# A change to a kernel

A Trainium2 kernel in raw Bass. Each change is traced through the code before it is run; then its result is given, and at the end why.

## The inputs

From the reference program:

~~~python
kernel_name = 'mk_cond_seq_d1_seqx_r8_09b598'
~~~

The reference program's inputs, by name, type and shape:

~~~text
x: float32 [128, 32, 128]
itok_B_6_14: int32 [128]
L0_cond_ln_g: float32 [128]
L0_cond_ln_b: float32 [128]
L0_cond_subj_emb: float32 [32, 64]
L0_cond_hyp_w1: float32 [64, 128]
L0_cond_hyp_b1: float32 [128]
L0_cond_hyp_w2: float32 [128, 128]
L0_cond_hyp_b2: float32 [128]
L0_cond_sty_w1: float32 [128, 64]
L0_cond_sty_b1: float32 [64]
L0_cond_sty_w2: float32 [64, 256]
L0_cond_sty_b2: float32 [256]
L0_cond_router_w: float32 [128, 8]
L0_cond_exp_w1: float32 [8, 128, 512]
L0_cond_exp_b1: float32 [8, 512]
L0_cond_exp_w2: float32 [8, 512, 128]
L0_cond_exp_b2: float32 [8, 128]
~~~

## The kernel

This version passes the check below.

~~~python
import concourse.bass as bass
from concourse import mybir
from contextlib import ExitStack
B, T, D = 128, 32, 128
E, FF = 8, 512
SE, SH, S2 = 64, 128, 64
P = 128
FC = FF // P
TOPK = 2
PHASE_T = 8
PHASES = T // PHASE_T
FIRST_PHASE = (0, 1, PHASES)
GROUPS = len(FIRST_PHASE) - 1
T0 = [p * PHASE_T for p in FIRST_PHASE]
LOAD_T = 8
CHUNK = 4
NCH = T // CHUNK
ROW = D + 2
TILES_BY = [TOPK * B * PHASE_T * (p + 1) // P - (E - 1) for p in range(PHASES)]
TILES_BY[-1] += 2 * (E - 1)
NT = TILES_BY[-1]
REGION = T * B + P
ZEROS_AT = E * REGION
TABLE_ROWS = ZEROS_AT + (E - 1) * P
AHEAD = 40
SPREAD = 22
H_AHEAD = 3
MEAN_PE, VAR_PE = 5, 5
NOWHERE = 1 << 20
RING = 12
EPS_LN, EPS_IN, EPS_SP = 1e-5, 1e-8, 1e-8
BIG = 1e30
def later(i, n):
    return i >= n if isinstance(i, int) else True
def is_tile(i):
    return 0 <= i < NT if isinstance(i, int) else True
def each_tile(eng, n_tiles, step):
    for k in range(RING):
        step(0, k)
    with eng.Fori(1, NT // RING, 1) as turn:
        for k in range(RING):
            step(turn, k)
    for i in range(NT // RING * RING, n_tiles):
        step(i // RING, i % RING)
def conditional_moe_kernel(nc, x, ids, ln_g, ln_b, subj_emb, hyp_w1, hyp_b1, hyp_w2, hyp_b2,
                           sty_w1, sty_b1, sty_w2, sty_b2, router_w, exp_w1, exp_b1, exp_w2, exp_b2, out):
    fp32, i32 = mybir.dt.float32, mybir.dt.int32
    ALU, ACT, AX = mybir.AluOpType, mybir.ActivationFunctionType, mybir.AxisListType
    ctx = ExitStack()
    with ctx:
        def sb(name, shape, dt=fp32):
            return ctx.enter_context(nc.sbuf_tensor(name, shape, dt))
        def sem(name):
            return ctx.enter_context(nc.semaphore(name))
        rows = nc.dram_tensor("rows", [TABLE_ROWS, ROW], fp32, kind="Internal").ap()
        results = nc.dram_tensor("results", [TOPK * B * T, D], fp32, kind="Internal").ap()
        X = sb("X", [P, T, D])
        Z = sb("Z", [P, T, D])
        Q = sb("Q", [P, T, D])
        H = sb("H", [P, T, ROW])
        W1 = sb("W1", [P, E * FF])
        W2 = sb("W2", [P, E * FC * D])
        b1raw = sb("b1raw", [E * FC, P])
        B1 = sb("B1", [P, E * FC])
        B2 = sb("B2", [P, E * D])
        ident = sb("ident", [P, P])
        lower = sb("lower", [P, P])
        ones = sb("ones", [P, (T - PHASE_T) * E])
        filling = sb("filling", [P, ROW])
        idx = sb("idx", [P, 1], i32)
        se = sb("se", [P, SE])
        seT = sb("seT", [SE, P])
        hyp1T = sb("hyp1T", [SH, P])
        hyp2T = sb("hyp2T", [SH, P])
        sty1T = sb("sty1T", [S2, P])
        w_hyp1 = sb("w_hyp1", [SE, SH])
        w_hyp2 = sb("w_hyp2", [SH, SH])
        w_sty1 = sb("w_sty1", [SH, S2])
        w_sty2 = sb("w_sty2", [S2, 2 * D])
        b_hyp1 = sb("b_hyp1", [SH, 1])
        b_hyp2 = sb("b_hyp2", [SH, 1])
        b_sty1 = sb("b_sty1", [S2, 1])
        b_sty2 = sb("b_sty2", [1, 2 * D])
        w_router = sb("w_router", [D, E])
        gB = sb("gB", [P, D])
        bB = sb("bB", [P, D])
        stats = sb("stats", [P, T, 6])
        st = sb("st", [P, 6, T])
        gam = sb("gam", [P, 4, D])
        co = sb("co", [P, 10, D])
        mk = sb("mk", [P, TOPK, T * E])
        rt = sb("rt", [P, 6, T * E])
        rs = sb("rs", [P, 12, T])
        gate = sb("gate", [P, TOPK, T])
        tie = sb("tie", [P, E])
        tie_i = sb("tie_i", [P, E], i32)
        both = sb("both", [P, E * T])
        scan = sb("scan", [P, GROUPS + E * T])
        cnt = sb("cnt", [P, 4, PHASES * E])
        first = sb("first", [P, PHASES * E])
        first_i = sb("first_i", [P, PHASES * E], i32)
        come = sb("come", [P, PHASES + 1, E])
        place = sb("place", [P, TOPK, T], i32)
        whole_i = sb("whole_i", [P, 2, PHASES, E], i32)
        whole = sb("whole", [P, PHASES + 1, E])
        seg = sb("seg", [P, 3, PHASES * E])
        seg_end = sb("seg_end", [P, PHASES * E + 1])
        jump = sb("jump", [P, PHASES * E + 1])
        next_expert = sb("next_expert", [P, PHASES * E])
        passed = sb("passed", [P, PHASES * E])
        steps_by = sb("steps_by", [P, 2, PHASES * E])
        tile_no = sb("tile_no", [P, 2])
        at = sb("at", [P, 1])
        at_i = sb("at_i", [P, 1], i32)
        fill_f = sb("fill_f", [1, E])
        row_of = sb("row_of", [1, NT], i32)
        bias_of = sb("bias_of", [1, NT], i32)
        expert_of = sb("expert_of", [1, NT], i32)
        fill_at = sb("fill_at", [1, E], i32)
        tile_in = sb("tile_in", [P, RING, ROW])
        hT = sb("hT", [P, 2, P])
        w1_tile = sb("w1_tile", [P, 2, FF])
        w2_tile = sb("w2_tile", [P, 4, FC * D])
        hid = sb("hid", [P, 2, FC, P])
        y = sb("y", [P, RING, D])
        ps = ctx.enter_context(nc.psum_tensor("ps", [P, 8, 512], fp32))
        pSeT, pHyp1, pHyp2, pSty1 = ps[0:SE, 0, 0:P], ps[0:SH, 0, P:2 * P], ps[0:SH, 0, 2 * P:3 * P], ps[0:S2, 0, 3 * P:4 * P]
        pSty = ps[:, 1, 0:2 * D]
        pMean, pVar = ps[:, 2, :], ps[:, 3, :]
        pLogit = [ps[:, bank, 2 * D:2 * D + T * E] for bank in (2, 1)]
        pCount = ps[:, 0, 0:2 * PHASES * E]
        pList = ps[0:1, 0, 256:256 + 2 * NT]
        pHT = [ps[:, 4 + n, :] for n in range(4)]
        pHid = [ps[:, 2 * n:2 * n + 2, 0:2 * P].rearrange("p b (c r) -> p b c r", r=P) for n in range(2)]
        pB1 = ps[:, 0, P:P + E * FC]
        pTile, pY = [ps[:, 4 + n, 0:P] for n in range(2)], [ps[:, 6 + n, 0:D] for n in range(2)]
        x_in = [sem(f"x_in{c}") for c in range(T // LOAD_T)]
        ids_in, se_in, style_in, norm_in = sem("ids_in"), sem("se_in"), sem("style_in"), sem("norm_in")
        w1_in, w2_in, b1_in, b2_in = sem("w1_in"), sem("w2_in"), sem("b1_in"), sem("b2_in")
        ident_ready, consts = sem("ident_ready"), sem("consts")
        pool_step, dve_step, act_step = sem("pool_step"), sem("dve_step"), sem("act_step")
        seT_ps, seT_sb, hyp1_ps, hyp1_sb, hyp2_ps, hyp2_sb, sty1_ps, sty1_sb, sty_ps = (
            sem(n) for n in ("seT_ps", "seT_sb", "hyp1_ps", "hyp1_sb", "hyp2_ps", "hyp2_sb", "sty1_ps", "sty1_sb", "sty_ps"))
        gamma_ln = sem("gamma_ln")
        var_ready, sd_ready, rsd_ready, z_ready, z_act, mean_ps = (
            sem(n) for n in ("var_ready", "sd_ready", "rsd_ready", "z_ready", "z_act", "mean_ps"))
        zc_ready, sq_ready, var_ps, vt_ready, sdt_ready = (
            sem(n) for n in ("zc_ready", "sq_ready", "var_ps", "vt_ready", "sdt_ready"))
        h_ready, hT_ps, hT_sb, logit_ps = sem("h_ready"), sem("hT_ps"), sem("hT_sb"), sem("logit_ps")
        d_ready, exp_ready, runs_ready, count_ps = sem("d_ready"), sem("exp_ready"), sem("runs_ready"), sem("count_ps")
        second_ready = sem("second_ready")
        place_ready, gate_ready, fill_ready, list_ready, list_ps, tiles_ready = (
            sem(n) for n in ("place_ready", "gate_ready", "fill_ready", "list_ready", "list_ps", "tiles_ready"))
        b1_ps, b1_sb = sem("b1_ps"), sem("b1_sb")
        sent = [[sem(f"sent{c}_{k}") for k in range(TOPK)] for c in range(NCH)]
        filled = sem("filled")
        loaded = [sem(f"loaded{n}") for n in range(RING)]
        returned = [sem(f"returned{n}") for n in range(RING)]
        to_return = sem("to_return")
        tile_ps, tile_sb, hid_ps, hid_sb, y_ps, y_sum, y_sb = (
            sem(n) for n in ("tile_ps", "tile_sb", "hid_ps", "hid_sb", "y_ps", "y_sum", "y_sb"))
        w2_ready = sem("w2_ready")
        to_bias = sem("to_bias")
        back_in = [[sem(f"back{c}_{k}") for k in range(TOPK)] for c in range(NCH)]
        out_ready, out_done = (
            sem(n) for n in ("out_ready", "out_done"))
        block = ctx.enter_context(nc.Block())
        def tiles_left(n):
            return 16 * n
        chunks_of = [range(T0[g] // CHUNK, T0[g + 1] // CHUNK) for g in range(GROUPS)]
        res = results.rearrange("(k b t) d -> k b t d", k=TOPK, b=B)
        @block.sync
        def _(sp):
            for c in range(T // LOAD_T):
                t = slice(c * LOAD_T, (c + 1) * LOAD_T)
                sp.dma_start(X[:, t, :], x[:, t, :]).then_inc(x_in[c], 16)
            sp.wait_ge(style_in, 16 * 8)
            sp.wait_ge(se_in, 16)
            sp.dma_start(W1[:, :].rearrange("d (e f) -> d e f", e=E), exp_w1.rearrange("e d f -> d e f")).then_inc(w1_in, 16)
            sp.dma_start(b1raw[:, :], exp_b1.rearrange("e (c p) -> (e c) p", p=P)).then_inc(b1_in, 16)
            sp.dma_start(B2[:, :], exp_b2.rearrange("(a e) d -> a (e d)", a=1).to_broadcast([P, E * D])).then_inc(b2_in, 16)
            sp.dma_start(W2[:, :].rearrange("p (n d) -> p n d", d=D), exp_w2.rearrange("e (c p) d -> p (e c) d", p=P)).then_inc(w2_in, 16)
            sp.wait_ge(consts, 1)
            sp.dma_start(rows[ZEROS_AT:TABLE_ROWS, :].rearrange("(n p) w -> p n w", p=P),
                         filling[:, :].rearrange("p (a w) -> p a w", a=1).to_broadcast([P, E - 1, ROW])).then_inc(filled, 16)
            def fill():
                sp.wait_ge(fill_ready, 1)
                for e in range(E):
                    r = sp.value_load(fill_at[0:1, e:e + 1], min_val=0, max_val=TABLE_ROWS - P)
                    sp.dma_start(rows[bass.ds(r, P), :], filling[:, :]).then_inc(filled, 16)
            def load(turn, k):
                i = turn * RING + k
                r = sp.value_load(row_of[0:1, bass.ds(i, 1)], min_val=0, max_val=TABLE_ROWS - P)
                if later(turn, 1):
                    sp.wait_ge(returned[k], tiles_left(turn))
                sp.dma_start(tile_in[:, k, :], rows[bass.ds(r, P), :]).then_inc(loaded[k], 16)
            def loads(first, last):
                lo, hi = max(-(-first // RING), 1), last // RING
                for i in range(first, min(lo * RING, last)):
                    load(i // RING, i % RING)
                if hi > lo:
                    with sp.Fori(lo, hi, 1) as turn:
                        for k in range(RING):
                            load(turn, k)
                for i in range(max(hi, lo) * RING, last):
                    load(i // RING, i % RING)
            for p in range(PHASES):
                sp.wait_ge(tiles_ready, 1 if p < FIRST_PHASE[1] else 2)
                for c in range(p * PHASE_T // CHUNK, (p + 1) * PHASE_T // CHUNK):
                    for k in range(TOPK):
                        sp.wait_ge(sent[c][k], 16 * CHUNK)
                if p == PHASES - 1:
                    sp.wait_ge(filled, 16 * (E + 1))
                loads(TILES_BY[p - 1] if p else 0, TILES_BY[p])
                if p == 0:
                    fill()
            for n in range(RING):
                sp.wait_ge(returned[n], tiles_left(len(range(n, NT, RING))))
            for c in range(NCH):
                t = slice(c * CHUNK, (c + 1) * CHUNK)
                sp.dma_start(Z[:, t, :], res[0][:, t, :]).then_inc(back_in[c][0], 16)
                sp.dma_start(Q[:, t, :], res[1][:, t, :]).then_inc(back_in[c][1], 16)
            for c in range(NCH):
                t = slice(c * CHUNK, (c + 1) * CHUNK)
                sp.wait_ge(out_ready, c + 1)
                sp.dma_start(out[:, t, :], X[:, t, :]).then_inc(out_done, 16)
            sp.wait_ge(out_done, 16 * NCH)
        @block.gpsimd
        def _(pool):
            steps = [0]
            def settle(ins):
                steps[0] += 1
                ins.then_inc(pool_step, 1)
                pool.wait_ge(pool_step, steps[0])
            settle(pool.memset(ident[:, :], 0.0))
            pool.affine_select(out=ident[:, :], in_=ident[:, :], compare_op=ALU.not_equal, fill=1.0,
                               base=0, pattern=[[-1, P]], channel_multiplier=1).then_inc(ident_ready, 1)
            pool.memset(ones[:, :], 1.0).then_inc(ident_ready, 1)
            pool.wait_ge(ids_in, 16)
            pool.indirect_dma_start(out=se[:, :], out_offset=None, in_=subj_emb[:, :],
                                    in_offset=bass.IndirectOffsetOnAxis(ap=idx[:, 0:1], axis=0)).then_inc(se_in, 16)
            pool.memset(lower[:, :], 1.0)
            pool.memset(scan[:, :], 0.0)
            settle(pool.memset(filling[:, :], 0.0))
            pool.iota(filling[:, D + 1:D + 2].bitcast(i32), [[0, 1]], base=NOWHERE, channel_multiplier=0)
            pool.affine_select(out=lower[:, :], in_=lower[:, :], compare_op=ALU.is_gt, fill=0.0,
                               base=0, pattern=[[1, P]], channel_multiplier=-1)
            pool.iota(at_i[:, :], [[0, 1]], base=0, channel_multiplier=P)
            pool.iota(first_i[:, :], [[0, PHASES], [REGION, E]], base=-1, channel_multiplier=0)
            pool.memset(come[:, :, :], 0.0)
            pool.memset(whole[:, :, :], 0.0)
            pool.memset(seg_end[:, :], 0.0)
            pool.memset(next_expert[:, :], 1.0)
            settle(pool.memset(passed[:, :], 0.0))
            for p in range(PHASES):
                pool.memset(next_expert[:, p * E + E - 1:p * E + E], float(1 - E) if p < PHASES - 1 else 0.0)
            settle(pool.iota(tie_i[:, :], [[-1, E]], base=E, channel_multiplier=0))
            pool.tensor_copy(at[:, :], at_i[:, :])
            pool.tensor_copy(first[:, :], first_i[:, :])
            pool.tensor_copy(tie[:, :], tie_i[:, :]).then_inc(consts, 1)
            settle(pool.iota(H[:, :, D + 1:D + 2].bitcast(i32), [[1, T], [0, 1]], base=0, channel_multiplier=T))
            def send(t, k):
                pool.indirect_dma_start(out=rows[:, :], out_offset=bass.IndirectOffsetOnAxis(ap=place[:, k, t:t + 1], axis=0),
                                        in_=H[:, t, :], in_offset=None).then_inc(sent[t // CHUNK][k], 16)
            def turn_over(c):
                pool.wait_ge(sent[c][0], 16 * CHUNK)
                t = slice(c * CHUNK, (c + 1) * CHUNK)
                pool.iota(H[:, t, D + 1:D + 2].bitcast(i32), [[1, CHUNK], [0, 1]], base=B * T + c * CHUNK, channel_multiplier=T)
                settle(pool.tensor_copy(H[:, t, D:D + 1], gate[:, 1, t].rearrange("p (t a) -> p t a", a=1)))
            def sends(which):
                for s in which:
                    p, r = divmod(s, TOPK * PHASE_T)
                    k, t = r // PHASE_T, p * PHASE_T + r % PHASE_T
                    if r == 0 and p in FIRST_PHASE:
                        g = FIRST_PHASE.index(p)
                        pool.wait_ge(h_ready, T0[g + 1] // CHUNK)
                        pool.wait_ge(place_ready, 2 * g + 2)
                        pool.wait_ge(gate_ready, g + 1)
                    if k == 1 and t % CHUNK == 0:
                        turn_over(t // CHUNK)
                    send(t, k)
            limit = pool.to_reg(TOPK * B * T - 1)
            def give_back(turn, k):
                i = turn * RING + k
                pool.wait_ge(y_sb, i + 1)
                if not isinstance(i, int):
                    pool.sem_inc(to_return, 1)
                pool.indirect_dma_start(out=results[:, :],
                                        out_offset=bass.IndirectOffsetOnAxis(ap=tile_in[:, k, D + 1:D + 2].bitcast(i32), axis=0),
                                        in_=y[:, k, :], in_offset=None,
                                        bounds_check=limit, oob_is_err=False).then_inc(returned[k], 16)
            sends(range(AHEAD))
            left = TOPK * T - AHEAD
            looped = -(-SPREAD // RING)
            for i in range(looped * RING):
                give_back(i // RING, i % RING)
                done, now = (left * min(a, SPREAD) // SPREAD for a in (i, i + 1))
                sends(range(AHEAD + done, AHEAD + now))
            with pool.Fori(looped, NT // RING, 1) as turn:
                for k in range(RING):
                    give_back(turn, k)
            for i in range(NT // RING * RING, NT):
                give_back(i // RING, i % RING)
        @block.scalar
        def _(act):
            act.dma_start(idx[:, :], ids.rearrange("(b a) -> b a", a=1)).then_inc(ids_in, 16)
            act.dma_start(w_hyp1[:, :], hyp_w1).then_inc(style_in, 16)
            act.dma_start(w_hyp2[:, :], hyp_w2).then_inc(style_in, 16)
            act.dma_start(w_sty1[:, :], sty_w1).then_inc(style_in, 16)
            act.dma_start(w_sty2[:, :], sty_w2).then_inc(style_in, 16)
            act.dma_start(b_hyp1[:, :], hyp_b1.rearrange("(b a) -> b a", a=1)).then_inc(style_in, 16)
            act.dma_start(b_hyp2[:, :], hyp_b2.rearrange("(b a) -> b a", a=1)).then_inc(style_in, 16)
            act.dma_start(b_sty1[:, :], sty_b1.rearrange("(b a) -> b a", a=1)).then_inc(style_in, 16)
            act.dma_start(b_sty2[:, :], sty_b2.rearrange("(a b) -> a b", a=1)).then_inc(style_in, 16)
            act.dma_start(w_router[:, :], router_w).then_inc(norm_in, 16)
            act.dma_start(gB[:, :], ln_g.rearrange("(a b) -> a b", a=1).to_broadcast([P, D])).then_inc(norm_in, 16)
            act.dma_start(bB[:, :], ln_b.rearrange("(a b) -> a b", a=1).to_broadcast([P, D])).then_inc(norm_in, 16)
            def layer_sd(c):
                t = slice(c * LOAD_T, (c + 1) * LOAD_T)
                act.wait_ge(var_ready, c + 1)
                act.activation(st[:, 2, t], st[:, 1, t], ACT.Sqrt).then_inc(sd_ready, 1)
            def layer_norm(c):
                act.wait_ge(rsd_ready, c + 1)
                for t in range(c * LOAD_T + LOAD_T // 2, (c + 1) * LOAD_T):
                    last = act.activation(Z[:, t, :], X[:, t, :], ACT.Identity, scale=st[:, 3, t:t + 1], bias=st[:, 5, t:t + 1])
                last.then_inc(z_act, 1)
            layer_sd(0)
            act.wait_ge(style_in, 16 * 8)
            act.wait_ge(hyp1_ps, 1)
            act.activation(hyp1T[:, :], pHyp1, ACT.Relu, bias=b_hyp1[:, :]).then_inc(hyp1_sb, 1)
            layer_sd(1)
            layer_norm(0)
            act.wait_ge(hyp2_ps, 1)
            act.activation(hyp2T[:, :], pHyp2, ACT.Identity, bias=b_hyp2[:, :]).then_inc(hyp2_sb, 1)
            layer_sd(2)
            layer_norm(1)
            act.wait_ge(sty1_ps, 1)
            act.activation(sty1T[:, :], pSty1, ACT.Relu, bias=b_sty1[:, :]).then_inc(sty1_sb, 1)
            layer_sd(3)
            layer_norm(2)
            layer_norm(3)
            act.wait_ge(sty_ps, 1)
            act.activation(gam[:, 0, :], pSty[:, 0:D], ACT.Abs).then_inc(act_step, 1)
            act.wait_ge(act_step, 1)
            act.activation(gam[:, 1, :], gam[:, 0, :], ACT.Exp, scale=-1.0).then_inc(act_step, 1)
            act.wait_ge(act_step, 2)
            act.activation(gam[:, 2, :], gam[:, 1, :], ACT.Ln, bias=1.0).then_inc(gamma_ln, 1)
            for n in range(NCH):
                act.wait_ge(zc_ready, n + 1)
                act.activation(Q[:, 4 * n:4 * n + 4, :], Q[:, 4 * n:4 * n + 4, :], ACT.Square).then_inc(sq_ready, 1)
            act.wait_ge(vt_ready, 1)
            act.activation(co[:, 3, :], co[:, 2, :], ACT.Sqrt).then_inc(sdt_ready, 1)
            def turned_out(chunks):
                for n in chunks:
                    act.wait_ge(hT_ps, n + 1)
                    act.activation(Q[:, 4 * n:4 * n + 4, :], pHT[n % 4].rearrange("p (t d) -> p t d", d=P), ACT.Copy).then_inc(hT_sb, 1)
            def exponentials(g):
                te = slice(T0[g] * E, T0[g + 1] * E)
                t = slice(T0[g], T0[g + 1])
                act.wait_ge(d_ready, g + 1)
                act.activation(rt[:, 1, te], rt[:, 0, te], ACT.Exp)
                act.wait_ge(second_ready, g + 1)
                act.activation(rs[:, 8, t], rs[:, 2, t], ACT.Exp).then_inc(exp_ready, 1)
            act.wait_ge(var_ps, 1)
            act.wait_ge(vt_ready, 1)
            act.wait_ge(b1_ps, 1)
            act.activation(B1[:, :], pB1, ACT.Copy).then_inc(b1_sb, 1)
            turned_out(range(H_AHEAD))
            exponentials(0)
            turned_out(range(H_AHEAD, NCH))
            exponentials(1)
            act.wait_ge(tiles_ready, GROUPS)
            act.wait_ge(b1_sb, 1)
            def step(turn, k):
                i = turn * RING + k
                if is_tile(i - 1):
                    b = act.value_load(bias_of[0:1, bass.ds(i - 1, 1)], min_val=0, max_val=(E - 1) * FC)
                    if later(i, 3):
                        act.wait_ge(y_ps, i - 2)
                    for c in range(FC):
                        if c % 2 == 0:
                            act.wait_ge(hid_ps, 2 * i - 1 + c // 2)
                            act.sem_inc(to_bias, 1)
                        last = act.activation(hid[:, (k - 1) % 2, c, :], pHid[(k - 1) % 2][:, c // 2, c % 2, :], ACT.Relu, bias=B1[:, bass.ds(b + c, 1)])
                    last.then_inc(hid_sb, 1)
                if is_tile(i - 3):
                    m = (k - 3) % RING
                    act.wait_ge(y_sum, i - 2)
                    act.activation(y[:, m, :], y[:, m, :], ACT.Copy, scale=tile_in[:, m, D:D + 1]).then_inc(y_sb, 1)
            each_tile(act, NT + 3, step)
        @block.vector
        def _(dve):
            steps = [0]
            def settle(ins):
                steps[0] += 1
                ins.then_inc(dve_step, 1)
                dve.wait_ge(dve_step, steps[0])
            def over_t(ap, n):
                return ap.rearrange("p (a d) -> p a d", a=1).to_broadcast([P, n, D])
            def over_e(ap, n):
                return ap.rearrange("p (t a) -> p t a", a=1).to_broadcast([P, n, E])
            V = nc.vector
            MEAN, VAR, SD, RSD, TMP, MRSD = range(6)
            def layer_stats(c):
                dve.wait_ge(x_in[c], 16)
                for t in range(c * LOAD_T, (c + 1) * LOAD_T):
                    last = V.bn_stats(stats[:, t, :], X[:, t, :])
                settle(last)
                t = slice(c * LOAD_T, (c + 1) * LOAD_T)
                me, mo, ve, vo = (stats[:, t, n] for n in (1, 4, 2, 5))
                V.tensor_tensor(st[:, MEAN, t], me, mo, ALU.add)
                V.tensor_tensor(st[:, VAR, t], ve, vo, ALU.add)
                settle(V.tensor_tensor(st[:, TMP, t], me, mo, ALU.subtract))
                V.tensor_scalar(st[:, MEAN, t], st[:, MEAN, t], 0.5, None, ALU.mult)
                V.tensor_scalar(st[:, VAR, t], st[:, VAR, t], 1.0 / D, EPS_LN, ALU.mult, ALU.add)
                settle(V.scalar_tensor_tensor(st[:, TMP, t], st[:, TMP, t], 0.25, st[:, TMP, t], ALU.mult, ALU.mult))
                V.tensor_tensor(st[:, VAR, t], st[:, VAR, t], st[:, TMP, t], ALU.add).then_inc(var_ready, 1)
            def layer_norm(c):
                t = slice(c * LOAD_T, (c + 1) * LOAD_T)
                dve.wait_ge(sd_ready, c + 1)
                settle(V.reciprocal(st[:, RSD, t], st[:, SD, t]))
                V.scalar_tensor_tensor(st[:, MRSD, t], st[:, MEAN, t], -1.0, st[:, RSD, t], ALU.mult, ALU.mult).then_inc(rsd_ready, 1)
                for t in range(c * LOAD_T, c * LOAD_T + LOAD_T // 2):
                    last = V.tensor_scalar(Z[:, t, :], X[:, t, :], st[:, MEAN, t:t + 1], st[:, RSD, t:t + 1], ALU.subtract, ALU.mult)
                last.then_inc(z_ready, 1)
            for c in range(T // LOAD_T + 1):
                if c < T // LOAD_T:
                    layer_stats(c)
                if c == 0:
                    dve.wait_ge(seT_ps, 1)
                    V.tensor_copy(seT[:, :], pSeT).then_inc(seT_sb, 1)
                if c >= 1:
                    layer_norm(c - 1)
            MZ, VZ, VT, SDT, RT, GG, MT, G2, A, C = range(10)
            dve.wait_ge(norm_in, 16 * 3)
            V.tensor_tensor(co[:, G2, :], gB[:, :], gB[:, :], ALU.mult)
            dve.wait_ge(z_act, T // LOAD_T)
            dve.wait_ge(z_ready, T // LOAD_T)
            V.tensor_reduce(co[:, RT, :], Z[:, 4 * MEAN_PE:, :].rearrange("p t d -> p d t"), AX.X, ALU.add)
            dve.wait_ge(mean_ps, 1)
            settle(V.tensor_reduce(co[:, MZ, :], pMean.rearrange("p (t d) -> p d t", d=D), AX.X, ALU.add))
            settle(V.tensor_tensor(co[:, MZ, :], co[:, MZ, :], co[:, RT, :], ALU.add))
            settle(V.tensor_scalar(co[:, MZ, :], co[:, MZ, :], 1.0 / T, None, ALU.mult))
            for n in range(NCH):
                V.tensor_tensor(Q[:, 4 * n:4 * n + 4, :], Z[:, 4 * n:4 * n + 4, :], over_t(co[:, MZ, :], 4), ALU.subtract).then_inc(zc_ready, 1)
            dve.wait_ge(gamma_ln, 1)
            settle(V.scalar_tensor_tensor(gam[:, 3, :], pSty[:, 0:D], 0.0, gam[:, 2, :], ALU.max, ALU.add))
            settle(V.tensor_scalar(gam[:, 3, :], gam[:, 3, :], EPS_SP, None, ALU.add))
            V.tensor_tensor(co[:, GG, :], gB[:, :], gam[:, 3, :], ALU.mult)
            settle(V.tensor_tensor(co[:, MT, :], co[:, MZ, :], gB[:, :], ALU.mult))
            settle(V.tensor_tensor(co[:, MT, :], co[:, MT, :], bB[:, :], ALU.add))
            settle(V.tensor_tensor(co[:, MT, :], bB[:, :], co[:, MT, :], ALU.subtract))
            V.tensor_tensor(co[:, MT, :], co[:, MT, :], gam[:, 3, :], ALU.mult)
            dve.wait_ge(sq_ready, NCH)
            V.tensor_reduce(co[:, RT, :], Q[:, 4 * VAR_PE:, :].rearrange("p t d -> p d t"), AX.X, ALU.add)
            dve.wait_ge(var_ps, 1)
            settle(V.tensor_reduce(co[:, VZ, :], pVar.rearrange("p (t d) -> p d t", d=D), AX.X, ALU.add))
            settle(V.tensor_tensor(co[:, VZ, :], co[:, VZ, :], co[:, RT, :], ALU.add))
            settle(V.scalar_tensor_tensor(co[:, VT, :], co[:, VZ, :], 1.0 / T, co[:, G2, :], ALU.mult, ALU.mult))
            V.tensor_scalar(co[:, VT, :], co[:, VT, :], EPS_IN, None, ALU.add).then_inc(vt_ready, 1)
            dve.wait_ge(sdt_ready, 1)
            settle(V.reciprocal(co[:, RT, :], co[:, SDT, :]))
            V.tensor_tensor(co[:, A, :], co[:, GG, :], co[:, RT, :], ALU.mult)
            settle(V.tensor_tensor(co[:, C, :], co[:, MT, :], co[:, RT, :], ALU.mult))
            settle(V.tensor_tensor(co[:, C, :], co[:, C, :], pSty[:, D:2 * D], ALU.add))
            def make_h(n):
                t = slice(4 * n, 4 * n + 4)
                settle(V.tensor_tensor(H[:, t, 0:D], Z[:, t, :], over_t(co[:, A, :], 4), ALU.mult))
                V.tensor_tensor(H[:, t, 0:D], H[:, t, 0:D], over_t(co[:, C, :], 4), ALU.add).then_inc(h_ready, 1)
            D0, EX, S0, D1, GE, S1 = range(6)
            def route(g):
                phases = range(FIRST_PHASE[g], FIRST_PHASE[g + 1])
                n, ts = T0[g + 1] - T0[g], slice(T0[g], T0[g + 1])
                cols = slice(T0[g] * E, T0[g + 1] * E)
                te = lambda ap: ap[:, cols].rearrange("p (t e) -> p t e", e=E)
                ste = lambda ap: ap[:, cols].rearrange("p (s t e) -> p s t e", t=PHASE_T, e=E)
                set_ = lambda ap: ap[:, cols].rearrange("p (s e t) -> p s t e", t=PHASE_T, e=E)
                tie_bc = tie[:, :].rearrange("p (a e) -> p a e", a=1).to_broadcast([P, n, E])
                J = slice(phases[0] * E, (phases[-1] + 1) * E)
                logit = pLogit[g]
                dve.wait_ge(logit_ps, g + 1)
                settle(V.tensor_reduce(rs[:, 0, ts], te(logit), AX.X, ALU.max))
                V.tensor_tensor(te(rt[:, D0, :]), te(logit), over_e(rs[:, 0, ts], n), ALU.subtract).then_inc(d_ready, 1)
                dve.wait_ge(d_ready, g + 1)
                settle(V.scalar_tensor_tensor(te(rt[:, S0, :]), te(rt[:, D0, :]), 0.0, tie_bc, ALU.is_ge, ALU.mult))
                settle(V.tensor_reduce(rs[:, 1, ts], te(rt[:, S0, :]), AX.X, ALU.max))
                settle(V.tensor_tensor(te(mk[:, 0, :]), te(rt[:, S0, :]), over_e(rs[:, 1, ts], n), ALU.is_equal))
                settle(V.scalar_tensor_tensor(rt[:, D1, cols], mk[:, 0, cols], -BIG, rt[:, D0, cols], ALU.mult, ALU.add))
                V.tensor_reduce(rs[:, 2, ts], te(rt[:, D1, :]), AX.X, ALU.max).then_inc(second_ready, 1)
                dve.wait_ge(second_ready, g + 1)
                settle(V.tensor_tensor(te(rt[:, GE, :]), te(rt[:, D1, :]), over_e(rs[:, 2, ts], n), ALU.is_ge))
                settle(V.tensor_tensor(te(rt[:, GE, :]), te(rt[:, GE, :]), tie_bc, ALU.mult))
                settle(V.tensor_reduce(rs[:, 3, ts], te(rt[:, GE, :]), AX.X, ALU.max))
                settle(V.tensor_tensor(te(mk[:, 1, :]), te(rt[:, GE, :]), over_e(rs[:, 3, ts], n), ALU.is_equal))
                both_g = both[:, cols]
                s0 = g + T0[g] * E
                scan_g = scan[:, s0 + 1:s0 + 1 + n * E]
                settle(V.tensor_tensor(set_(both), ste(mk[:, 0, :]), ste(mk[:, 1, :]), ALU.add))
                settle(V.tensor_tensor_scan(scan_g, ones[:, 0:n * E], both_g, 0.0, ALU.mult, ALU.add))
                s1 = s0 + n * E
                ends, starts = scan[:, s0 + PHASE_T:s1 + 1:PHASE_T], scan[:, s0:s1 - PHASE_T + 1:PHASE_T]
                V.tensor_tensor(cnt[:, 0, J], ends, starts, ALU.subtract).then_inc(runs_ready, 1)
                V.tensor_tensor(cnt[:, 1, J], first[:, J], starts, ALU.subtract)
                dve.wait_ge(exp_ready, g + 1)
                settle(V.tensor_reduce(rs[:, 4, ts], te(rt[:, EX, :]), AX.X, ALU.add))
                settle(V.reciprocal(rs[:, 5, ts], rs[:, 4, ts]))
                settle(V.tensor_tensor(rs[:, 6, ts], rs[:, 8, ts], rs[:, 5, ts], ALU.mult))
                settle(V.tensor_tensor(rs[:, 7, ts], rs[:, 5, ts], rs[:, 6, ts], ALU.add))
                dve.wait_ge(count_ps, g + 1)
                V.tensor_tensor(cnt[:, 2, J], cnt[:, 1, J], pCount[:, J], ALU.add)
                for p in phases:
                    settle(V.tensor_tensor(come[:, p + 1, :], come[:, p, :], pCount[:, (PHASES + p) * E:(PHASES + p + 1) * E], ALU.add))
                V.tensor_tensor(cnt[:, 3, J].rearrange("p (s e) -> p s e", e=E), cnt[:, 2, J].rearrange("p (s e) -> p s e", e=E),
                                come[:, phases[0]:phases[-1] + 1, :], ALU.add)
                settle(V.reciprocal(rs[:, 9, ts], rs[:, 7, ts]))
                V.tensor_tensor(gate[:, 1, ts], rs[:, 6, ts], rs[:, 9, ts], ALU.mult)
                V.tensor_tensor(H[:, ts, D], rs[:, 5, ts], rs[:, 9, ts], ALU.mult).then_inc(gate_ready, 1)
                settle(V.tensor_tensor(both_g.rearrange("p (j t) -> p j t", t=PHASE_T), scan_g.rearrange("p (j t) -> p j t", t=PHASE_T),
                                       cnt[:, 3, J].rearrange("p (j a) -> p j a", a=1).to_broadcast([P, len(phases) * E, PHASE_T]), ALU.add))
                V.tensor_tensor(ste(rt[:, S0, :]), set_(both), ste(mk[:, 0, :]), ALU.mult)
                settle(V.tensor_tensor(ste(rt[:, S1, :]), set_(both), ste(mk[:, 1, :]), ALU.mult))
                V.tensor_reduce(rs[:, 10, ts], te(rt[:, S0, :]), AX.X, ALU.add)
                settle(V.tensor_reduce(rs[:, 11, ts], te(rt[:, S1, :]), AX.X, ALU.add))
                V.tensor_copy(place[:, 0, ts], rs[:, 10, ts]).then_inc(place_ready, 1)
                V.tensor_copy(place[:, 1, ts], rs[:, 11, ts]).then_inc(place_ready, 1)
            def list_tiles(g):
                known = FIRST_PHASE[g + 1]
                J = slice(0, known * E)
                pe_ = lambda ap: ap.rearrange("p (s e) -> p s e", e=E)
                full = min(known, PHASES - 1)
                if known == PHASES:
                    settle(V.scalar_tensor_tensor(fill_f[:, :], first[0:1, 0:E], 1.0, come[0:1, PHASES, :], ALU.add, ALU.add))
                    V.tensor_copy(fill_at[:, :], fill_f[:, :]).then_inc(fill_ready, 1)
                    V.tensor_scalar(whole_i[:, 0, full, :], come[:, known, :], float(P - 1), None, ALU.add)
                settle(V.tensor_copy(whole_i[:, 0, 0:full, :], come[:, 1:full + 1, :]))
                settle(V.tensor_scalar(whole_i[:, 1, 0:known, :], whole_i[:, 0, 0:known, :], P.bit_length() - 1, P.bit_length() - 1,
                                       ALU.logical_shift_right, ALU.logical_shift_left))
                settle(V.tensor_copy(whole[:, 1:known + 1, :], whole_i[:, 1, 0:known, :]))
                V.tensor_tensor(pe_(seg[:, 1, J]), whole[:, 0:known, :], pe_(first[:, J]), ALU.add)
                settle(V.tensor_tensor(pe_(seg[:, 0, J]), whole[:, 1:known + 1, :], whole[:, 0:known, :], ALU.subtract))
                settle(V.tensor_tensor_scan(seg_end[:, 1:known * E + 1], ones[:, J], seg[:, 0, J], 0.0, ALU.mult, ALU.add))
                V.tensor_scalar(jump[:, known * E:known * E + 1], seg_end[:, known * E:known * E + 1], -1.0, float(ZEROS_AT - 1), ALU.mult, ALU.add)
                V.tensor_scalar(passed[:, J], seg_end[:, 1:known * E + 1], at[:, 0:1], None, ALU.is_le)
                settle(V.tensor_tensor(jump[:, J], seg[:, 1, J], seg_end[:, J], ALU.subtract))
                V.tensor_tensor(steps_by[:, 1, J], passed[:, J], next_expert[:, J], ALU.mult)
                settle(V.tensor_tensor(seg[:, 2, J], jump[:, 1:known * E + 1], jump[:, J], ALU.subtract))
                settle(V.tensor_tensor(steps_by[:, 0, J], passed[:, J], seg[:, 2, J], ALU.mult))
                settle(V.tensor_reduce(tile_no[:, :], steps_by[:, :, J], AX.X, ALU.add))
                V.tensor_tensor(tile_no[:, 0:1], tile_no[:, 0:1], at[:, :], ALU.add).then_inc(list_ready, 1)
            def tiles_out(g):
                tiles = slice(0, TILES_BY[0]) if g == 0 else slice(TILES_BY[0], NT)
                dve.wait_ge(list_ps, g + 1)
                row, expert = pList[:, 0:NT], pList[:, NT:2 * NT]
                V.tensor_scalar(bias_of[:, tiles], expert[:, tiles], float(FC), None, ALU.mult)
                V.tensor_scalar(expert_of[:, tiles], expert[:, tiles], float(FF), None, ALU.mult)
                V.tensor_copy(row_of[:, tiles], row[:, tiles]).then_inc(tiles_ready, 1)
                dve.wait_ge(tiles_ready, g + 1)
            dve.wait_ge(consts, 1)
            for n in range(H_AHEAD):
                make_h(n)
            route(0)
            for n in range(H_AHEAD, NCH):
                make_h(n)
            list_tiles(0)
            tiles_out(0)
            route(1)
            list_tiles(1)
            tiles_out(1)
            dve.wait_ge(w1_in, 16)
            dve.wait_ge(w2_in, 16)
            dve.wait_ge(b2_in, 16)
            def step(turn, k):
                i = turn * RING + k
                if is_tile(i):
                    w = dve.value_load(expert_of[0:1, bass.ds(i, 1)], min_val=0, max_val=(E - 1) * FF)
                    dve.wait_ge(tile_ps, i + 1)
                    if later(i, 2):
                        dve.wait_ge(hid_ps, 2 * i - 2)
                    V.tensor_copy(hT[:, k % 2, :], pTile[k % 2])
                    V.tensor_copy(w1_tile[:, k % 2, :], W1[:, bass.ds(w, FF)]).then_inc(tile_sb, 1)
                    V.tensor_copy(w2_tile[:, k % 4, :], W2[:, bass.ds(w, FC * D)]).then_inc(w2_ready, 1)
                if is_tile(i - 2):
                    m = (k - 2) % RING
                    w = dve.value_load(expert_of[0:1, bass.ds(i - 2, 1)], min_val=0, max_val=(E - 1) * FF)
                    dve.wait_ge(y_ps, i - 1)
                    V.tensor_tensor(y[:, m, :], pY[m % 2], B2[:, bass.ds(w // FC, D)], ALU.add).then_inc(y_sum, 1)
            each_tile(dve, NT + 2, step)
            for c in range(NCH):
                t = slice(c * CHUNK, (c + 1) * CHUNK)
                dve.wait_ge(back_in[c][0], 16)
                dve.wait_ge(back_in[c][1], 16)
                settle(V.tensor_tensor(Z[:, t, :], Z[:, t, :], Q[:, t, :], ALU.add))
                V.tensor_tensor(X[:, t, :], X[:, t, :], Z[:, t, :], ALU.add).then_inc(out_ready, 1)
        @block.tensor
        def _(pe):
            mm = nc.tensor.matmul
            pe.wait_ge(ident_ready, 2)
            pe.wait_ge(se_in, 16)
            nc.tensor.transpose(pSeT, se[:, :], ident[:, :]).then_inc(seT_ps, 1)
            pe.wait_ge(style_in, 16 * 8)
            pe.wait_ge(seT_sb, 1)
            mm(pHyp1, w_hyp1[:, :], seT[:, :], start=True, stop=True).then_inc(hyp1_ps, 1)
            def sum_z(n):
                pe.wait_ge(z_act if n % 2 else z_ready, n // 2 + 1)
                return mm(pMean, ident[:, :], Z[:, 4 * n:4 * n + 4, :].rearrange("p t d -> p (t d)"), start=(n == 0), stop=(n == MEAN_PE - 1))
            pe.wait_ge(hyp1_sb, 1)
            mm(pHyp2, w_hyp2[:, :], hyp1T[:, :], start=True, stop=True).then_inc(hyp2_ps, 1)
            sum_z(0)
            pe.wait_ge(hyp2_sb, 1)
            mm(pSty1, w_sty1[:, :], hyp2T[:, :], start=True, stop=True).then_inc(sty1_ps, 1)
            for n in range(1, MEAN_PE):
                last = sum_z(n)
            last.then_inc(mean_ps, 1)
            pe.wait_ge(sty1_sb, 1)
            mm(pSty, sty1T[:, :], w_sty2[:, :], start=True, stop=False)
            mm(pSty, ones[0:1, 0:P], b_sty2[:, :], start=False, stop=True).then_inc(sty_ps, 1)
            for n in range(VAR_PE):
                pe.wait_ge(sq_ready, n + 1)
                last = mm(pVar, ident[:, :], Q[:, 4 * n:4 * n + 4, :].rearrange("p t d -> p (t d)"), start=(n == 0), stop=(n == VAR_PE - 1))
            last.then_inc(var_ps, 1)
            pe.wait_ge(b1_in, 16)
            nc.tensor.transpose(pB1, b1raw[:, :], ident[0:E * FC, 0:E * FC]).then_inc(b1_ps, 1)
            def turn_h(n):
                pe.wait_ge(h_ready, n + 1)
                if n >= 4:
                    pe.wait_ge(hT_sb, n - 3)
                for a in range(4):
                    last = nc.tensor.transpose(pHT[n % 4][:, a * P:(a + 1) * P], H[:, 4 * n + a, 0:D], ident[:, :])
                last.then_inc(hT_ps, 1)
            def logits(n):
                pe.wait_ge(hT_sb, n + 1)
                for t in range(4 * n, 4 * n + 4):
                    last = mm(pLogit[0 if t < T0[1] else 1][:, t * E:(t + 1) * E], Q[:, t, :], w_router[:, :], start=True, stop=True)
                return last
            pe.wait_ge(consts, 1)
            pe.wait_ge(b1_sb, 1)
            def counts(g):
                J = slice(FIRST_PHASE[g] * E, FIRST_PHASE[g + 1] * E)
                pe.wait_ge(runs_ready, g + 1)
                mm(pCount[:, J], lower[:, :], cnt[:, 0, J], start=True, stop=True)
                mm(pCount[:, PHASES * E + J.start:PHASES * E + J.stop], ones[:, 0:P], cnt[:, 0, J],
                   start=True, stop=True).then_inc(count_ps, 1)
            def list_turned(g):
                pe.wait_ge(list_ready, g + 1)
                for a in range(2):
                    last = mm(pList[:, a * NT:(a + 1) * NT], tile_no[:, a:a + 1], ident[:, 0:NT], start=True, stop=True)
                last.then_inc(list_ps, 1)
            pe.wait_ge(norm_in, 16 * 3)
            for n in range(NCH):
                turn_h(n)
                if n >= 1:
                    last = logits(n - 1)
                if n == T0[1] // CHUNK:
                    last.then_inc(logit_ps, 1)
                if n == H_AHEAD - 1:
                    counts(0)
                if n == NCH - 1:
                    list_turned(0)
            logits(NCH - 1).then_inc(logit_ps, 1)
            counts(1)
            list_turned(1)
            pe.wait_ge(tiles_ready, GROUPS)
            pe.wait_ge(hT_sb, NCH)
            def turn_rows(turn, k):
                i = turn * RING + k
                if later(i, 2):
                    pe.wait_ge(tile_sb, i - 1)
                pe.wait_ge(loaded[k], 16 * (turn + 1))
                nc.tensor.transpose(pTile[k % 2], tile_in[:, k, 0:D], ident[:, :]).then_inc(tile_ps, 1)
            def first_product(i, k):
                if later(i, 2):
                    pe.wait_ge(hid_sb, i - 1)
                pe.wait_ge(tile_sb, i + 1)
                for c in range(FC):
                    last = mm(pHid[k % 2][:, c // 2, c % 2, :], w1_tile[:, k % 2, c * P:(c + 1) * P], hT[:, k % 2, :], start=True, stop=True)
                    if c % 2 == 1:
                        last.then_inc(hid_ps, 1)
            def second_product(i, k):
                pe.wait_ge(w2_ready, i + 1)
                if later(i, 2):
                    pe.wait_ge(y_sum, i - 1)
                pe.wait_ge(hid_sb, i + 1)
                for c in range(FC):
                    last = mm(pY[k % 2], hid[:, k % 2, c, :], w2_tile[:, k % 4, c * D:(c + 1) * D], start=(c == 0), stop=(c == FC - 1))
                last.then_inc(y_ps, 1)
            def step(turn, k):
                i = turn * RING + k
                if is_tile(i):
                    turn_rows(turn, k)
                if is_tile(i - 1):
                    first_product(i - 1, k - 1)
                if is_tile(i - 2):
                    second_product(i - 2, (k - 2) % RING)
            each_tile(pe, NT + 2, step)
_INS = ['x', 'itok_B_6_14', 'L0_cond_ln_g', 'L0_cond_ln_b', 'L0_cond_subj_emb', 'L0_cond_hyp_w1', 'L0_cond_hyp_b1',
        'L0_cond_hyp_w2', 'L0_cond_hyp_b2', 'L0_cond_sty_w1', 'L0_cond_sty_b1', 'L0_cond_sty_w2', 'L0_cond_sty_b2',
        'L0_cond_router_w', 'L0_cond_exp_w1', 'L0_cond_exp_b1', 'L0_cond_exp_w2', 'L0_cond_exp_b2']
def kernel(**inputs):
    import numpy as _np
    import concourse.bacc as _bacc
    from concourse import mybir as _mybir
    from concourse.bass_utils import run_bass_kernel_spmd as _run
    nc = _bacc.Bacc("TRN2", target_bir_lowering=False, num_devices=1)
    arrays, args = {}, []
    for name in _INS:
        a = _np.ascontiguousarray(inputs[name])
        arrays[f"in_{name}_dram"] = a
        args.append(nc.dram_tensor(f"in_{name}_dram", a.shape, _mybir.dt.from_np(a.dtype), kind="ExternalInput").ap())
    args.append(nc.dram_tensor("out_0_dram", (B, T, D), _mybir.dt.float32, kind="ExternalOutput").ap())
    conditional_moe_kernel(nc, *args)
    r = _run(nc, [arrays], core_ids=[0])
    return r.results[0]["out_0_dram"]
~~~

## The check

Each version is built for the chip and then run in the instruction-level simulator with its race detector on. The run must end, and the outputs must be finite and agree with the reference within bounds. A version can fail by a data race, a semaphore race, a deadlock, NaN or inf, wrong values, a read of memory that it has not written, or a refusal by the build. The simulator fills memory that was never written with NaN and refuses most reads of bytes that still belong to an earlier tile.

## Change 1, to the kernel above

~~~diff
--- before.py
+++ after.py
@@ -24,7 +24,7 @@
 TABLE_ROWS = ZEROS_AT + (E - 1) * P
 AHEAD = 40
 SPREAD = 22
-H_AHEAD = 3
+H_AHEAD = 2
 MEAN_PE, VAR_PE = 5, 5
 NOWHERE = 1 << 20
 RING = 12
~~~

### Trace

1. The diff has one hunk: `H_AHEAD = 3` becomes `H_AHEAD = 2`. The constant is used on three engines.
   - ACT: `turned_out(range(H_AHEAD))` and `turned_out(range(H_AHEAD, NCH))`, around `exponentials(0)`.
   - DVE: the two `make_h` loops, around `route(0)`.
   - PE: `if n == H_AHEAD - 1: counts(0)`.
   - It touches semaphores h_ready, hT_ps, hT_sb, logit_ps, d_ready, runs_ready and count_ps, plus buffers H and Q and the pHT banks. No shape, address or bank assignment changes.

2. Constants. `FIRST_PHASE = (0, 1, PHASES)` with PHASES = 32/8 = 4 gives T0 = [0, 8, 32]. CHUNK = 4, so NCH = 8 and `T0[1] // CHUNK` = 2. Group 0 covers t = 0..7, which is chunks 0 and 1. Producing only two chunks of H before `route(0)` therefore supplies all of group 0's data. The open question is whether the order on each queue still lets group 0's logits be announced.

3. DVE order now: `make_h(0)` and `make_h(1)` bring h_ready to 2. Then `route(0)` starts with `dve.wait_ge(logit_ps, g + 1)`, so logit_ps >= 1 is needed. Only after `route(0)` returns does `make_h(2)` run and bring h_ready to 3. Inside `route(0)`, runs_ready is incremented by the `cnt[:, 0, J]` subtraction, well after the logit_ps wait.

4. ACT order now: `turned_out` for chunks 0 and 1 waits for hT_ps 1 and 2 and gives hT_sb 1 and 2. `exponentials(0)` then waits for `d_ready` 1, which DVE increments in `route(0)` after the logit_ps wait. ACT itself adds no new obstacle to chunks 0 and 1; hT_sb = 2 is reachable.

5. PE loop by hand, `for n in range(NCH)`:
   - n = 0: `turn_h(0)` waits for h_ready 1, which is met, and increments hT_ps to 1. No logits. `n == T0[1] // CHUNK` is 0 == 2, false. `n == H_AHEAD - 1` is 0 == 1, false.
   - n = 1: `turn_h(1)` waits for h_ready 2, which is met, and hT_ps becomes 2. `logits(0)` waits for hT_sb 1, which is met. 1 == 2 is false, so logit_ps is not incremented. `n == H_AHEAD - 1` is 1 == 1, true, so `counts(0)` runs `pe.wait_ge(runs_ready, g + 1)`, needing runs_ready >= 1.
   - n = 2 would hold `turn_h(2)`, `logits(1)` and `last.then_inc(logit_ps, 1)`, the first logit_ps increment.

6. Can runs_ready reach 1 while PE sits at n = 1? Its only increment is in DVE's `route`, behind `dve.wait_ge(logit_ps, 1)`. The increments of logit_ps are the PE one at n = 2 and the one after the loop, `logits(NCH - 1).then_inc(logit_ps, 1)`. Both follow `counts(0)` in the PE program. A wait stalls the PE queue ahead of them, so PE waits for DVE and DVE waits for PE. The cycle is closed.

7. Is there a second cycle even without that one? At n = 2, `turn_h(2)` does `pe.wait_ge(h_ready, n + 1)`, needing 3, and that comes before logit_ps is incremented. `make_h(2)` now sits after `route(0)`, which needs logit_ps. That is a second, independent cycle. With the old value 3, `make_h(2)` preceded `route(0)`, and `counts(0)` fell at n = 2 after the logit_ps increment in the same iteration, so both were open.

8. The rest of the machine: ACT stops in `exponentials(0)` on d_ready. Pool gets h_ready >= 2 for group 0 but stops at `place_ready` 2, which `route(0)` never reaches. SP stops at tiles_ready 1. None of them can increment logit_ps or runs_ready.

9. Does anything fail earlier? Up to the stall, PE writes pHT[0], pHT[1] (banks 4, 5) and part of pLogit[0], ordered by h_ready and hT_sb as written. ACT reads pHT behind hT_ps. H chunks 0 and 1 are written before h_ready rises. No operand changes, so no build rule on operands is newly met, and no unwritten bytes are read before the stall.

10. Weighing: the wait cycle depends only on program order per engine and occurs on every schedule. No race or value fault comes before it. The forecast is a deadlock, with PE at runs_ready, DVE at logit_ps and the others behind them.

Verdict before the run: it deadlocks (chance of passing: 1 in 100).

### Result

The version deadlocked.

~~~text
DeadlockException: Deadlock detected!
simulate(): machine quiescent with 62 timeline(s) still parked — deadlock:
  core 0 I-1351: parked on SemWait { wait: SyncWait { sync_type: semaphore, id: 147, ant_name: Some("place_ready"), wait_mode: sem_ge_imm, wait_value: Some(2), wait_reg: None }, receive_overhead_ns: 8 }
  core 0 I-1800: parked on SemWait { wait: SyncWait { sync_type: semaphore, id: 142, ant_name: Some("d_ready"), wait_mode: sem_ge_imm, wait_value: Some(1), wait_reg: None }, receive_overhead_ns: 8 }
  core 0 I-3591: parked on SemWait { wait: SyncWait { sync_type: semaphore, id: 141, ant_name: Some("logit_ps"), wait_mode: sem_ge_imm, wait_value: Some(1), wait_reg: None }, receive_overhead_ns: 7 }
[cut]
~~~

## Trying a fix

Steps 6 and 7 found it: the parked wait on `logit_ps` for 1 is DVE's, behind which `d_ready` 1 and `place_ready` 2 park. A repair must put `logits(1)` with its increment before both `counts(0)` and `turn_h(2)`; moving `counts(0)` alone leaves step 7's cycle.

~~~diff
--- before.py
+++ after.py
@@ -648,11 +648,10 @@
             pe.wait_ge(norm_in, 16 * 3)
             for n in range(NCH):
+                if n == H_AHEAD:
+                    logits(n - 1).then_inc(logit_ps, 1)
+                    counts(0)
                 turn_h(n)
-                if n >= 1:
-                    last = logits(n - 1)
-                if n == T0[1] // CHUNK:
-                    last.then_inc(logit_ps, 1)
-                if n == H_AHEAD - 1:
-                    counts(0)
+                if n >= 1 and n != H_AHEAD:
+                    logits(n - 1)
                 if n == NCH - 1:
                     list_turned(0)
~~~

PE now needs only `h_ready` 2 and `hT_sb` 2 to announce group 0, so `route(0)` can supply `runs_ready`, then receive `count_ps` and let `make_h(2)` follow. Each chunk's logits still run once. The moved matmuls keep their banks, and DVE's earlier reads of `pMean` precede `h_ready`. A race formerly covered by the wait for `h_ready` 3 is the remaining risk; the traced uses show none, so passing is very likely. Chance of passing: 93 in 100.

The patched version passed the check.

The pass fits both cycles: PE now announces group 0 before it waits for `runs_ready` or `h_ready` 3, though the patched version was not run on a chip. The patch removes both at once, so the pass does not show what either would do alone. What the try says a repair must do holds only while DVE keeps `make_h(2)` after `route(0)`. It cures the fault and keeps `H_AHEAD = 2`. It gives up turning chunk 2 ahead of `logits(1)`, which the new DVE order rules out anyway. It also ties the announcement to `H_AHEAD`, so 1 would announce group 0 after `logits(0)`, without chunk 1.

## Why change 1 failed

The deciding rule comes from the code: each engine's program meets its waits in order, so a wait that stands ahead of an increment it depends on, directly or through another engine's waits, never ends. Before the change, `make_h(2)` before `route(0)` and `counts(0)` after the increment protected these lines. The Trainium skill's page on debugging hangs names an unsatisfiable set of semaphore waits as a cause of hangs, so a chip would hang too (not run).

The trace in hindsight. The forecast was right. Steps 5 to 7 decided it, and they hold. Step 8's predicted stops for ACT and Pool are confirmed by the printed waits. Its stop for SP at `tiles_ready` and PE's stop at `runs_ready` are not in the printed part of the message. The second cycle of step 7 is real in the code, but the run stops before it; the patched version removes it too, since the increment of `logit_ps` now precedes `turn_h(2)`.

To carry over. When a change moves a wait or an increment in an engine's program, list the increments that the engine issues after each wait concerned, and check that none of them is needed, directly or through other engines, before that wait can end.
